# A change to a kernel

A Trainium2 kernel in Tile. Each change is traced through the code before it is run; then its result is given, and at the end why.

## The inputs

From the reference program:

~~~python
kernel_name = 'mk_adj_resnorm_d2_adj_256_4917a7'
_drawn_inputs = setup_inputs
def setup_inputs(seed: int = 0):
    np.random.seed(seed)
    _w = jnp.asarray
    def _rec_inputs():
        import jax
        import jax.numpy as jnp
        _gk = jax.random.key(seed)
        x = -0.0002928 + 1 * jax.random.normal(jax.random.fold_in(_gk, 1), (8, 2048, 256), jnp.float32)
        _a = jax.random.bernoulli(jax.random.fold_in(_gk, 2), 0.00390625, (2048, 2048))
        _a = jnp.logical_or(_a, jnp.swapaxes(_a, -1, -2))
        _a = jnp.logical_or(_a, jnp.eye(2048, dtype=bool))
        adj = _a.astype(jnp.int32)
        return x, adj
    x, adj = _rec_inputs()
    def _L0_gnn_setup():
        import jax, jax.numpy as jnp
        import numpy as np
        ALPHA = 0.2
        NEG_INF = -1000000000000.0
        key = jax.random.key(seed)
        k1, k2, k3, k4, k5 = jax.random.split(key, 5)
        B, N, C_in, C_out = (8, 2048, 256, 256)
        inp = jax.random.normal(k1, (B, N, C_in), dtype=jnp.float32)
        adj = jax.random.randint(k2, (N, N), 0, 2, dtype=jnp.int32)
        limit = 1.414 * np.sqrt(6.0 / (C_in + C_out))
        W1 = jax.random.uniform(k3, (C_in, C_out), jnp.float32, -limit, limit)
        W2 = jax.random.uniform(k4, (C_in, C_out), jnp.float32, -limit, limit)
        W3 = jax.random.uniform(k5, (C_in, C_out), jnp.float32, -limit, limit)
        return {'inp': inp, 'adj': adj, 'W1': W1, 'W2': W2, 'W3': W3}
    _L0_gnn_all = _L0_gnn_setup()
    _L0_gnn_in = {k: v for k, v in _L0_gnn_all.items() if k in ('W1', 'W2', 'W3', )}
    del _L0_gnn_all
    def _L1_gnn_setup():
        import jax, jax.numpy as jnp
        import numpy as np
        IN_DIM = 256
        OUT_DIM = 64
        NUM_HEADS = 4
        ALPHA = 0.2
        NEG_INF = -9000000000000000.0
        key = jax.random.key(seed)
        k1, k2, k3, k4 = jax.random.split(key, 4)
        B, N = (4, 2048)
        h = jax.random.normal(k1, (B, N, IN_DIM), dtype=jnp.float32)
        adj = jax.random.randint(k2, (N, N), 0, 2, dtype=jnp.int32)
        W = jax.random.normal(k3, (IN_DIM, NUM_HEADS * OUT_DIM), dtype=jnp.float32) * (1.0 / np.sqrt(IN_DIM))
        a = jax.random.normal(k4, (2 * OUT_DIM,), dtype=jnp.float32) * (1.0 / np.sqrt(2 * OUT_DIM))
        return {'h': h, 'adj': adj, 'W': W, 'a': a}
    _L1_gnn_all = _L1_gnn_setup()
    _L1_gnn_in = {k: v for k, v in _L1_gnn_all.items() if k in ('W', 'a', )}
    del _L1_gnn_all
    return {
        "x": x,
        "adj": adj,
        "L0_gnn_W1": _L0_gnn_in["W1"],
        "L0_gnn_W2": _L0_gnn_in["W2"],
        "L0_gnn_W3": _L0_gnn_in["W3"],
        "L1_gnn_W": _L1_gnn_in["W"],
        "L1_gnn_a": _L1_gnn_in["a"],
    }
def setup_inputs(seed=0):
    import zlib
    import numpy as np
    out = dict(_drawn_inputs(seed))
    spreads = {}
    factors = {}
    for name, (base, spread) in spreads.items():
        noise = np.random.default_rng([zlib.crc32(name.encode()), seed]).standard_normal(out[name].shape)
        drawn = base * np.exp(spread * noise) if base else spread * noise
        out[name] = jnp.asarray(drawn.astype(out[name].dtype))
    for name, factor in factors.items():
        out[name] = (out[name] * factor).astype(out[name].dtype)
    return out
~~~

## The kernel

This version passes the check below. Parts that the changes do not touch are left out, as marked.

~~~python
from collections import deque
from contextlib import ExitStack
import concourse.bass as bass
import concourse.tile as tile
from concourse import mybir
from concourse.bass import ts
from concourse.masks import make_identity
from concourse._compat import with_exitstack
F32 = mybir.dt.float32
BF16 = mybir.dt.bfloat16
I32 = mybir.dt.int32
I16 = mybir.dt.int16
I8 = mybir.dt.int8
AF = mybir.ActivationFunctionType
ALU = mybir.AluOpType
AX = mybir.AxisListType
PSUM = bass.MemoryType.PSUM
AT = bass.IndirectOffsetOnAxis
P = 128
ALPHA = 0.2
EPS = 1e-5
H = 4
D = 64
MASKED = -127.0
DOWN = 2.0**-60
UP = 2.0**60
LOWEST = -3.0e38
SLOTS = (38, 24, 23, 21, 20, 19, 19, 18, 17, 17, 16, 15, 15, 14, 13, 12)
CHUNK = 2
RING = 16
LEAD = 5
FAR = float(2**16)
class Weights:
    def __init__(self, nc, const, tmp, ps_tile, w1, w2, w3, wq, a, C, tag):
        KC = C // P
        self.ident = const.tile([P, P], F32, tag="ident", name=f"{tag}ident")
        make_identity(nc, self.ident)
        self.mhalf = const.tile([P, 1], F32, tag="mhalf", name=f"{tag}mhalf")
        nc.gpsimd.memset(self.mhalf, -0.5)
        self.w3 = const.tile([P, KC, C], F32, tag="w3", name=f"{tag}w3_sb")
        self.wqs = const.tile([P, KC, C + 2 * H], F32, tag="wqs", name=f"{tag}wqs")
        self.A = const.tile([P, KC, C], F32, tag="A", name=f"{tag}A")
        a_bc = const.tile([P, 2 * D], F32, tag="a_bc", name=f"{tag}a_bc")
        w12 = tmp.tile([P, 2, KC, C], F32, tag="t", name=f"{tag}w12")
# ... lines 45 to 49 left out
        self.of = nc, tmp, ps_tile, C, tag
    def products(self):
        nc, tmp, ps_tile, C, tag = self.of
        w12, a_bc = self.given
        KC = C // P
        wT = tmp.tile([P, 2, KC, C], F32, tag="t", name=f"{tag}wT")
# ... lines 56 to 75 left out
        for k in range(KC):
            for j in range(2):
                prod = tmp.tile([P, H, D], F32, tag="t", name=f"{tag}wa_{k}_{j}")
# ... lines 79 to 87 left out
    def rows_of(self, nc, const, j, C):
        self.wd = const.tile([P, C // P, P], F32, tag="wd", name="wd")
        nc.gpsimd.memset(self.wd, 0.0)
        for k in range(C // P):
            nc.vector.tensor_copy(
                self.wd[:, k, :].rearrange("p (h r) -> p h r", h=H)[:, :, 0],
                self.wqs[:, k, C + (1 - j) * H : C + (2 - j) * H],
            )
# ... lines 96 to 108 left out
):
    nc = tc.nc
    B, N, C = x.shape
    NT = N // P
    KC = C // P
    HB = B // 2
    HC = HB * C
    HG = HB * H
    HW = HC // 2
    CD = C + H
    QW = 2 * CD
    offs = [sum(SLOTS[:t]) for t in range(NT)]
    total = sum(SLOTS)
    const = ctx.enter_context(tc.tile_pool(name="const", bufs=1))
    ring = ctx.enter_context(tc.tile_pool(name="ring", bufs=RING))
    xop = ctx.enter_context(tc.tile_pool(name="xown", bufs=2))
    xrp = ctx.enter_context(tc.tile_pool(name="xres", bufs=3))
    gp = ctx.enter_context(tc.tile_pool(name="g", bufs=2))
    wp = ctx.enter_context(tc.tile_pool(name="wide", bufs=4))
    qp = ctx.enter_context(tc.tile_pool(name="q", bufs=1))
    hsp = ctx.enter_context(tc.tile_pool(name="hs", bufs=2))
    ep = ctx.enter_context(tc.tile_pool(name="e", bufs=3))
    sp = ctx.enter_context(tc.tile_pool(name="small", bufs=4))
    ps = ctx.enter_context(tc.tile_pool(name="ps", bufs=4, space=PSUM))
    psa = ctx.enter_context(tc.tile_pool(name="psa", bufs=4, space=PSUM))
    def ps_tile(name):
        return ps.tile([P, 512], F32, tag="ps", name=name)
    def acc_tile(name):
        return psa.tile([P, 512], F32, tag="acc", name=name)
    def ring_tile(name):
        return ring.tile([P, CHUNK * 2 * QW], F32, tag="ring", name=name)
    def wide_tile(name):
        return wp.tile([P, 2 * QW], F32, tag="t", name=name)
    def gather(dst, table, index):
        nc.gpsimd.indirect_dma_start(
            out=dst, out_offset=None, in_=table, in_offset=AT(ap=index, axis=0),
            bounds_check=table.shape[0] - 1, oob_is_err=False,
        )
    def scatter(group, table, index, src):
        nc.gpsimd.engine_nop()
        ins = nc.gpsimd.indirect_dma_start(
            out=table, out_offset=AT(ap=index, axis=0), in_=src, in_offset=None
        )
        tc.declare_no_dep(ins.ins, group=group, reason="no row is written twice")
        tc.add_to_no_dep_group(group, ins.ins)
# ... lines 154 to 157 left out
    own_d = [tc.dram_tile([N, HG], F32, name=f"own_{h}") for h in range(2)]
# ... lines 159 to 162 left out
    ident = w.ident
# ... lines 164 to 168 left out
    count = xrp.tile([P, N], I16, tag="xr", name="count")
    nc.gpsimd.iota(count, pattern=[[1, N]], base=1, channel_multiplier=0)
    ids = const.tile([P, NT], F32, tag="ids", name="ids")
    nc.gpsimd.iota(
        ids, pattern=[[P, NT]], base=0, channel_multiplier=1, allow_small_or_imprecise_dtypes=True
    )
    meta = hsp.tile([P, NT, 64], I32, tag="hs", name="meta")
    nc.gpsimd.memset(meta, 0)
    cap = const.tile([P, NT], F32, tag="cap", name="cap")
# ... lines 178 to 180 left out
    ones = const.tile([P, P], F32, tag="ones", name="ones")
    nc.gpsimd.memset(ones, 1.0)
    deg = const.tile([P, NT], F32, tag="deg", name="deg")
    junk = hsp.tile([P, N], BF16, tag="hs", name="junk")
    def numbered(v):
        nc.vector.scalar_tensor_tensor(v, v.bitcast(I32), 0.0, count, ALU.is_gt, ALU.mult)
# ... lines 187 to 194 left out
    key = const.tile([P, NT], F32, tag="key", name="key")
    nc.vector.scalar_tensor_tensor(key, deg, float(N), ids, ALU.mult, ALU.subtract)
    nkey = const.tile([P, NT], F32, tag="nkey", name="nkey")
# ... lines 198 to 210 left out
    rank = const.tile([P, NT], F32, tag="rank", name="rank")
    ranki = const.tile([P, NT], I32, tag="ranki", name="ranki")
    sign = const.tile([P, NT // 2], F32, tag="sign", name="sign")
# ... lines 214 to 234 left out
    metas = wp.tile([P, NT, 64], I32, tag="t", name="metas")
    nc.scalar.dma_start(metas, meta_d.rearrange("(t p) n -> p t n", p=P))
    order = const.tile([P, NT], I32, tag="order", name="order")
    nc.vector.tensor_copy(order, metas[:, :, 0])
    degs = const.tile([P, NT], F32, tag="degs", name="degs")
    nc.vector.tensor_copy(degs, metas[:, :, 1])
    orderR = const.tile([P, NT, 2], I32, tag="orderR", name="orderR")
    orderP = const.tile([P, NT, 2], I32, tag="orderP", name="orderP")
    half = const.tile([P, NT, 2], F32, tag="half", name="half")
    oidx = const.tile([P, 2, 2, NT, 2], I32, tag="oidx", name="oidx")
    idx = const.tile([P, total], I32, tag="idx", name="idx")
    idx2 = const.tile([P, 2, SLOTS[0]], I32, tag="idx2", name="idx2")
    neg = const.tile([P, total], F32, tag="neg", name="neg")
# ... lines 248 to 251 left out
    for r in range(2):
        nc.vector.tensor_scalar(half[:, 0, r : r + 1], ids[:, 0:1], 0.0, float(r), ALU.mult, ALU.add)
    meta_r = meta_d.rearrange("(t r p) n -> p t r n", r=2, p=64)
    for c in range(2):
        nc.scalar.dma_start(orderR[64 * c : 64 * c + 64], meta_r[:, :, :, 0])
    for r in range(2):
        nc.vector.tensor_copy(orderR[:, 0, r : r + 1], order[:, 0:1])
    nc.vector.scalar_tensor_tensor(orderP, orderR, 2.0, half, ALU.mult, ALU.add)
    setup.__exit__(None, None, None)
    ctx.enter_context(tc.manual_schedule(engines={mybir.EngineType.Pool}))
    def checks():
        worst = wide_tile("worst")[:, :P]
        nc.gpsimd.memset(worst, 0.0)
        bad = const.tile([P, 2 * NT], F32, tag="bad", name="bad")
# ... lines 266 to 272 left out
        most = const.tile([P, 1], F32, tag="most", name="most")
# ... lines 274 to 283 left out
    def layernorm(y, dst, name):
        st = sp.tile([P, HB, nc.vector.BN_STATS_DIM], F32, tag="st", name=f"st_{name}", bufs=2)
        mv = sp.tile([P, HB, nc.vector.BN_AGGR_DIM], F32, tag="mv", name=f"mv_{name}")
# ... lines 287 to 291 left out
        rstd = sp.tile([P, HB], F32, tag="rstd", name=f"rstd_{name}")
        nc.gpsimd.tensor_scalar_add(rstd, mv[:, :, 1], EPS)
        nc.gpsimd.tensor_tensor(rstd, rstd, w.mhalf.to_broadcast([P, HB]), ALU.pow)
        nmr = sp.tile([P, HB], F32, tag="nmr", name=f"nmr_{name}")
# ... lines 296 to 305 left out
    def transposed(src, name, dst):
        for i in range(2):
            pt = ps_tile(f"ps_t_{name}_{i}")
            for j in range(4):
                nc.tensor.transpose(pt[:, ts(j, P)], src[:, ts(4 * i + j, P)], ident)
            yield
            nc.scalar.copy(dst[:, ts(i, 512)], pt)
        yield
# ... lines 314 to 328 left out
    class Unit:
        def __init__(self, layer, h, t):
            self.layer, self.h, self.t = layer, h, t
            self.K = SLOTS[t]
            self.name = f"{layer}_{h}_{t}"
            wide = self.K <= RING * CHUNK * 3 // 4
            self.parts = [(0, HB, None)] if wide else [(2 * q, 2, q) for q in range(2)]
            self.chunks = [[] for _ in self.parts]
            self.p = [None] * len(self.parts)
            self.ready = False
    scored, tabled = [0], [0]
# ... lines 340 to 344 left out
    def chunk_job(u, i, c):
        b0, nb, q = u.parts[i]
        size = CHUNK * HB // nb
        n = min(size, u.K - c * size)
        r = ring_tile(f"s_{u.name}_{i}_{c}")
        table = (xg, qg)[u.layer][u.h]
        w_ = table.shape[1] * nb // HB
        rows = r[:, : size * w_].rearrange("p (s w) -> p s w", s=size)
        table = table[:, :] if q is None else table.rearrange("n (q c) -> (n q) c", q=2)
        for s in range(n):
            k = c * size + s
            o = offs[u.t] + k
            gather(rows[:, s, :], table, idx[:, o : o + 1] if q is None else idx2[:, q, k : k + 1])
        u.chunks[i].append((rows, n, clock[0]))
    def pump():
        while jobs and credits[0] > 0 and jobs[0][0]():
            credits[0] -= 1
            jobs.popleft()[1]()
    listed = [False] * NT
    loaded = {}
    def list_job(t):
        r = ring_tile(f"nb_{t}")[:, :N]
        if t in up[:3]:
            gather(r.bitcast(I32), adj, order[:, t : t + 1])
        else:
            gather(r, edges[:, :], order[:, t : t + 1])
        loaded[t] = r
    def neighbours(t):
        K, o = SLOTS[t], offs[t]
# ... lines 374 to 379 left out
        m = sp.tile([P, 40], F32, tag="m", name=f"m_{t}")
# ... lines 381 to 388 left out
        far = sp.tile([P, 40], F32, tag="far", name=f"far_{t}", bufs=2)[:, :K]
# ... lines 390 to 393 left out
        if t == 0:
            for q in range(2):
                nc.vector.tensor_scalar(
                    idx2[:, q, :], idx[:, :K], 2.0, float(q), ALU.mult, ALU.add
                )
        listed[t] = True
    def before0(u):
        xo = xop.tile([P, HC], F32, tag="xo", name=f"xo_{u.name}")
        gather(xo, xg[u.h][:, :], order[:, u.t : u.t + 1])
        u.xr = xrp.tile([P, 2, HW], F32, tag="xr", name=f"xr_{u.name}")
        if u.t == 0:
            nc.sync.dma_start(u.xr.rearrange("p r c -> p (r c)"), xo)
        else:
            for r in range(2):
                for c in range(2):
                    nc.sync.dma_start(
                        u.xr[64 * c : 64 * c + 64, r, :], xo[64 * r : 64 * r + 64, ts(c, HW)]
                    )
        for _ in range(4):
            yield
        xT = wide_tile(f"xT_{u.name}")
        yield from transposed(xo, f"x_{u.name}", xT)
        while scored[0] < u.index - 1:
            yield
        u.g = gp.tile([P, HC], F32, tag="g", name=f"g_{u.name}")
        yield from projected(
            xT, w.A, f"g_{u.name}", lambda i, pp: nc.scalar.copy(u.g[:, ts(i, 512)], pp)
        )
        u.ready = True
    def logits0(u):
        while not u.ready:
            yield 0
        for i, (b0, nb, q) in enumerate(u.parts):
            n, K, o = f"{u.name}_{i}", u.K, offs[u.t]
            size = CHUNK * HB // nb
            e = ep.tile([P, nb, K], F32, tag="e", name=f"e_{n}")
            for k in range(K):
                c, s = divmod(k, size)
                while len(u.chunks[i]) <= c:
                    yield 0
                while clock[0] < u.chunks[i][c][2] + 3:
                    yield 0
                rows = u.chunks[i][c][0]
                for b in range(nb):
                    jt = sp.tile([P, C], BF16, tag="j", name=f"j_{n}_{k}_{b}", bufs=1)
                    nc.vector.tensor_tensor_reduce(
                        out=jt,
                        in0=rows[:, s, ts(b, C)],
                        in1=u.g[:, ts(b0 + b, C)],
                        scale=1.0,
                        scalar=0.0,
                        op0=ALU.mult,
                        op1=ALU.add,
                        accum_out=e[:, b, k : k + 1],
                    )
                yield nb / HB
            p = e
            wide = [P, nb, K]
            nc.vector.scalar_tensor_tensor(p, e, ALPHA, e, ALU.mult, ALU.max)
            nc.vector.tensor_tensor(
                p, p, neg[:, o : o + K].unsqueeze(1).to_broadcast(wide), ALU.add
            )
            m = sp.tile([P, nb], F32, tag="m0", name=f"m0_{n}")
            nc.vector.tensor_reduce(m, p, AX.X, ALU.max)
            nc.vector.tensor_tensor(p, p, m.unsqueeze(2).to_broadcast(wide), ALU.subtract)
            nc.scalar.activation(p, p, AF.Exp)
            yield 0
            sm = sp.tile([P, nb], F32, tag="s0", name=f"s0_{n}")
            nc.vector.tensor_reduce(sm, p, AX.X, ALU.add)
            nc.vector.reciprocal(sm, sm)
            nc.vector.tensor_tensor(p, p, sm.unsqueeze(2).to_broadcast(wide), ALU.mult)
            u.p[i] = p
            yield 0
    def add_slot(u, acc, i, k, rows, s):
        b0, nb, q = u.parts[i]
        w_ = (C, CD)[u.layer]
        for c in range(nb // 2):
            for r in range(2):
                rr = slice(64 * r, 64 * r + 64)
                bank, part = (r, c) if q is None else (q, r)
                nc.tensor.matmul(
                    acc[bank][64 * part : 64 * part + 64, :],
                    lhsT=ident[rr, rr],
                    rhs=rows[rr, s, c * 2 * w_ : (c + 1) * 2 * w_].rearrange(
                        "p (j w) -> p j w", j=2
                    )[:, :, :C],
                    start=(k == 0),
                    stop=(k == u.K - 1),
                    tile_position=(64 * r, 64 * part),
                )
    def sums0(u):
        acc = None
        for i, (b0, nb, q) in enumerate(u.parts):
            while u.p[i] is None:
                yield 0
            size = CHUNK * HB // nb
            if acc is None:
                acc = [acc_tile(f"acc_{u.name}_{r}") for r in range(2)]
            for k in range(u.K):
                c, s = divmod(k, size)
                rows, n, _ = u.chunks[i][c]
                for b in range(nb):
                    v = rows[:, s, ts(b, C)]
                    nc.scalar.activation(v, v, AF.Copy, scale=u.p[i][:, b, k : k + 1])
                while evictions:
                    evictions.popleft()()
                add_slot(u, acc, i, k, rows, s)
                if s == n - 1:
                    credits[0] += 1
                yield nb / HB
        def evict():
            u.hs = hsp.tile([P, HC], F32, tag="hs", name=f"hs_{u.name}")
            for r in range(2):
                nc.scalar.copy(u.hs[:, ts(r, HW)], acc[r])
        evictions.append(evict)
    def after0(u):
        h, t, n = u.h, u.t, u.name
        while evictions:
            evictions.popleft()()
        hs = u.hs
        hT = wide_tile(f"hT_{n}")
        yield from transposed(hs, f"h_{n}", hT)
        y = wide_tile(f"y0_{n}")[:, :HC]
        def residual(i, pp):
            nc.vector.scalar_tensor_tensor(
                y[:, ts(i, 512)], pp, 0.0, u.xr[:, i, :], ALU.max, ALU.add
            )
        yield from projected(hT, w.w3, f"h_{n}", residual)
        yb = y.rearrange("p (b c) -> p b c", b=HB)
        yield from layernorm(yb, yb, n)
        nc.sync.dma_start(x1s[h][ts(t, P), :], y)
        x1T = wide_tile(f"x1T_{n}")
        yield from transposed(y, f"x1_{n}", x1T)
        qrow = qp.tile([P, 2, QW], F32, tag="q", name=f"q_{n}")
        so = sp.tile([P, 2, HG // 2], F32, tag="so", name=f"so_{n}", bufs=2)
        for i in range(HB):
            r, j = divmod(i, 2)
            pq = ps_tile(f"ps_q_{n}_{i}")
            for k in range(KC):
                nc.tensor.matmul(
                    pq[:, : C + 2 * H],
                    lhsT=x1T[:, ts(i * KC + k, P)],
                    rhs=w.wqs[:, k, :],
                    start=(k == 0),
                    stop=(k == KC - 1),
                )
            yield
            nc.scalar.copy(qrow[:, r, ts(j, CD)], pq[:, :CD])
            nc.vector.tensor_copy(so[:, r, ts(j, H)], pq[:, CD : CD + H])
        if t == 0:
            nc.sync.dma_start(own_d[h][ts(t, P), :], so.rearrange("p r g -> p (r g)"))
        else:
            for c in range(2):
                nc.sync.dma_start(
                    own_d[h][ts(t, P), ts(c, HG // 2)].rearrange("(r p) g -> p r g", r=2),
                    so[64 * c : 64 * c + 64],
                )
        def store():
            for r in range(2):
                scatter(
                    f"q{h}",
                    qg[h].rearrange("n (q c) -> (n q) c", q=2),
                    orderP[:, t, r : r + 1],
                    qrow[:, r, :],
                )
            tabled[0] += 1
        late.append((clock[0] + 8, store))
    def before1(u):
        h, t = u.h, u.t
        u.own = sp.tile([P, HG], F32, tag="own", name=f"own_{u.name}")
        nc.sync.dma_start(u.own, own_d[h][ts(t, P), :])
        u.ready = True
        yield
    def logits1(u):
        while not u.ready:
            yield 0
        K, o = u.K, offs[u.t]
        for i, (b0, nb, q) in enumerate(u.parts):
            n = f"{u.name}_{i}"
            size = CHUNK * HB // nb
            groups = nb * H
            wide = [P, K, groups]
            so = u.own[:, b0 * H : b0 * H + groups].rearrange("p (b g) -> p b g", b=nb)
            e = ep.tile(wide, F32, tag="e", name=f"e_{n}")
            for c in range(-(-K // size)):
                while len(u.chunks[i]) <= c:
                    yield 0
                while clock[0] < u.chunks[i][c][2] + 5:
                    yield 0
                rows, ns, _ = u.chunks[i][c]
                nc.vector.tensor_tensor(
                    e[:, c * size : c * size + ns, :].rearrange("p s (b g) -> p s b g", b=nb),
                    rows[:, :ns, :].rearrange("p s (b w) -> p s b w", b=nb)[:, :, :, C:],
                    so.unsqueeze(1).to_broadcast([P, ns, nb, H]),
                    ALU.add,
                )
                yield ns * nb / HB
            p = e
            nc.vector.scalar_tensor_tensor(p, e, ALPHA, e, ALU.mult, ALU.max)
            nc.vector.tensor_tensor(
                p, p, neg[:, o : o + K].unsqueeze(2).to_broadcast(wide), ALU.add
            )
            yield 0
            m = sp.tile([P, HG], F32, tag="m1", name=f"m1_{n}")[:, :groups]
            nc.vector.tensor_reduce(m, p.rearrange("p k c -> p c k"), AX.X, ALU.max)
            nc.vector.tensor_tensor(p, p, m.unsqueeze(1).to_broadcast(wide), ALU.subtract)
            nc.scalar.activation(p, p, AF.Exp)
            yield 0
            yield 0
            sm = sp.tile([P, HG], F32, tag="s1", name=f"s1_{n}")[:, :groups]
            nc.vector.tensor_reduce(sm, p.rearrange("p k c -> p c k"), AX.X, ALU.add)
            nc.vector.reciprocal(sm, sm)
            pw = ps_tile(f"p_{n}")[:, : K * groups].rearrange("p (k c) -> p k c", k=K)
            nc.vector.tensor_tensor(pw, p, sm.unsqueeze(1).to_broadcast(wide), ALU.mult)
            u.p[i] = pw
            yield 0
    def sums1(u):
        u.xr = xrp.tile([P, 2, HW], F32, tag="xr", name=f"xr_{u.name}")
        nc.sync.dma_start(u.xr.rearrange("p r c -> p (r c)"), x1s[u.h][ts(u.t, P), :])
        acc = None
        while evictions:
            evictions.popleft()()
        for i, (b0, nb, q) in enumerate(u.parts):
            while u.p[i] is None:
                yield 0
            size = CHUNK * HB // nb
            if acc is None:
                acc = [acc_tile(f"acc_{u.name}_{r}") for r in range(2)]
            for c in range(-(-u.K // size)):
                rows, n, _ = u.chunks[i][c]
                k0 = c * size
                v = rows[:, :n, :].rearrange("p s (b w) -> p (s b) w", b=nb)
                v = v[:, :, :C].rearrange("p a (g d) -> p a g d", d=D)
                pv = u.p[i][:, k0 : k0 + n, :].rearrange("p k (b g) -> p (k b) g", b=nb)
                nc.vector.tensor_tensor(
                    v, v, pv.unsqueeze(3).to_broadcast([P, n * nb, H, D]), ALU.mult
                )
                for s in range(n):
                    add_slot(u, acc, i, k0 + s, rows, s)
                    if s == n - 1:
                        credits[0] += 1
                    yield nb / HB
        u.acc = acc
    def after1(u):
        h, t, n = u.h, u.t, u.name
        ex = wide_tile(f"ex_{n}")[:, :HC]
        for r in range(2):
            nc.scalar.activation(ex[:, ts(r, HW)], u.acc[r], AF.Exp)
        nc.scalar.activation(ex, ex, AF.Relu, bias=ones[:, 0:1], scale=-1.0)
        yield
        yield
        y = u.xr.rearrange("p r c -> p (r c)")
        nc.vector.tensor_tensor(y, y, ex, ALU.subtract)
        yield
        for r in range(2):
            nc.vector.scalar_tensor_tensor(
                u.xr[:, r, :], u.acc[r], 0.0, u.xr[:, r, :], ALU.max, ALU.add
            )
        yield
        o = wide_tile(f"o_{n}")[:, :HC].rearrange("p (b c) -> p b c", b=HB)
        yield from layernorm(y.rearrange("p (b c) -> p b c", b=HB), o, n)
        for r in range(2):
            for j in range(2):
                scatter(
                    "out",
                    out.rearrange("b n c -> (b n) c"),
                    oidx[:, h, j, t, r : r + 1],
                    o[:, 2 * r + j, :],
                )
            yield
# ... lines 664 to 666 left out
    for j, u in enumerate(units):
# ... lines 668 to 673 left out
        for i, (b0, nb, q) in enumerate(u.parts):
            size = CHUNK * HB // nb
            for c in range(-(-u.K // size)):
# ... lines 677 to 684 left out
    before = (before0, before1)
    logits = (logits0, logits1)
    sums = (sums0, sums1)
    after = (after0, after1)
    ahead = [0.0]
    def all_logits():
        for u in units:
            yield from logits[u.layer](u)
            scored[0] += 1
    def finish(u):
        yield from after[u.layer](u)
# ... lines 696 to 698 left out
    def tick(limit):
        pump()
        while late and late[0][0] <= clock[0]:
            late.popleft()[1]()
        for _ in range(2):
            if ahead[0] < limit:
                ahead[0] += next(stream, 0)
        for queue in queues:
            for _ in range(min(len(queue), 2)):
                if queue and next(queue[0], queue) is queue:
                    queue.popleft()
        clock[0] += 1
# ... lines 711 to 749 left out
):
    nc = tc.nc
    B, N, C = x.shape
    NT = N // P
    KC = C // P
    NCH = N // 512
    const = ctx.enter_context(tc.tile_pool(name="gconst", bufs=1))
    maskp = ctx.enter_context(tc.tile_pool(name="gmask", bufs=1))
    xp = ctx.enter_context(tc.tile_pool(name="gxrow", bufs=NT))
    widep = ctx.enter_context(tc.tile_pool(name="gwide", bufs=2 * H))
    valp = ctx.enter_context(tc.tile_pool(name="gval", bufs=1))
    tp = ctx.enter_context(tc.tile_pool(name="gt", bufs=4))
    ptp = ctx.enter_context(tc.tile_pool(name="gpT", bufs=2))
    ep = ctx.enter_context(tc.tile_pool(name="gepi", bufs=2))
    sp = ctx.enter_context(tc.tile_pool(name="gsmall", bufs=8))
    ps = ctx.enter_context(tc.tile_pool(name="gps", bufs=3, space=PSUM))
    psa = ctx.enter_context(tc.tile_pool(name="gpsa", bufs=2, space=PSUM))
    def ps_tile(name):
        return ps.tile([P, 1024], F32, tag="ps", name=name)
    def wide_tile(name):
        return widep.tile([P, N], F32, tag="wide", name=name)
# ... lines 771 to 773 left out
    ident = w.ident
    mask = maskp.tile([P, NT, N], I8, tag="mask", name="gmask")
    for it in range(NT):
        t = tp.tile([P, N], I32, tag="t", name=f"gadj_{it}")
        nc.scalar.dma_start(t, adj[ts(it, P), :])
        nc.vector.tensor_scalar(mask[:, it, :], t, 0.0, MASKED, ALU.is_le, ALU.mult)
    def batch(b):
        xrows = []
        for it in range(NT):
            t = xp.tile([P, C], F32, tag="x", name=f"gx_{it}")
            nc.sync.dma_start(t, x[b, ts(it, P), :])
            xrows.append(t)
        def transpose_rows(dst, name):
            for g in range(NT // 4):
                pt = ps_tile(f"gps_x_{name}_{g}").rearrange("p (k n) -> p k n", k=KC)
                for j in range(4):
                    for k in range(KC):
                        nc.tensor.transpose(
                            pt[:, k, ts(j, P)], xrows[4 * g + j][:, ts(k, P)], ident
                        )
                nc.vector.tensor_copy(dst[0][:, ts(g, 512)], pt[:, 0, :])
                nc.scalar.copy(dst[1][:, ts(g, 512)], pt[:, 1, :])
        def transpose_p(t, name):
            pT = ptp.tile([P, NT, P], F32, tag="pT", name=f"gpT_{name}")
            for half in range(2):
                pt = ps_tile(f"gps_t_{name}_{half}").rearrange("p (j n) -> p j n", n=P)
                for j in range(8):
                    nc.tensor.transpose(pt[:, j, :], t[:, ts(half * 8 + j, P)], ident)
                nc.scalar.copy(pT[:, ts(half, 8), :], pt)
            return pT
        def masked_max(t, it, name):
            mx = sp.tile([P, 1], F32, tag="mx", name=f"gmx_{name}")
# ... lines 806 to 815 left out
            nm = sp.tile([P, 1], F32, tag="nm", name=f"gnm_{name}")
            nc.vector.tensor_scalar_mul(nm, mx, -1.0)
            return nm
        def layernorm(y, dst, name):
            st = sp.tile([P, nc.vector.BN_STATS_DIM], F32, tag="st", name=f"gst_{name}")
            nc.vector.bn_stats(st, y)
            mv = sp.tile([P, nc.vector.BN_AGGR_DIM], F32, tag="mv", name=f"gmv_{name}")
            nc.vector.bn_aggr(mv, st)
            rstd = sp.tile([P, 1], F32, tag="rstd", name=f"grstd_{name}")
            nc.gpsimd.tensor_scalar_add(rstd, mv[:, 1:2], EPS)
            nc.gpsimd.tensor_tensor(rstd, rstd, w.mhalf, ALU.pow)
            nc.vector.tensor_scalar(dst, y, mv[:, 0:1], rstd, ALU.subtract, ALU.mult)
# ... lines 828 to 843 left out
        h3 = valp.tile([P, NT, C], F32, tag="val", name="gh3")
# ... lines 845 to 856 left out
        for it in range(NT):
            t = tp.tile([P, N], F32, tag="t", name=f"gt0_{it}")
# ... lines 859 to 872 left out
            sm = sp.tile([P, 1], F32, tag="sm0", name=f"gsm0_{it}")
            nc.scalar.activation(t, t, AF.Exp, bias=nm, accum_out=sm)
            pT = transpose_p(t, f"0_{it}")
            acc = psa.tile([P, 512], F32, tag="acc", name=f"gacc0_{it}")[:, :C]
# ... lines 877 to 880 left out
            rs = sp.tile([P, 1], F32, tag="rs0", name=f"grs0_{it}")
            nc.vector.reciprocal(rs, sm)
            u = ep.tile([P, C], F32, tag="u", name=f"gu0_{it}")
            nc.scalar.activation(u, acc, AF.Relu, scale=rs)
            y = ep.tile([P, C], F32, tag="y", name=f"gy0_{it}")
# ... lines 886 to 889 left out
        dT = tp.tile([P, N], F32, tag="t", name="gdT")
# ... lines 891 to 902 left out
        q = valp.tile([P, NT, C], F32, tag="val", name="gq")
        s = sp.tile([P, NT, H], F32, tag="s", name="gs", bufs=1)
# ... lines 905 to 925 left out
        for it in range(NT):
            sm = sp.tile([P, H], F32, tag="sm1", name=f"gsm1_{it}")
            acc = psa.tile([P, 512], F32, tag="acc", name=f"gacc1_{it}")[:, :C]
            for h in range(H):
                t = tp.tile([P, N], F32, tag="t", name=f"gt1_{it}_{h}")
# ... lines 931 to 944 left out
            rs = sp.tile([P, H], F32, tag="rs1", name=f"grs1_{it}")
            nc.vector.reciprocal(rs, sm)
            u = ep.tile([P, C], F32, tag="u", name=f"gu1_{it}")
# ... lines 948 to 953 left out
            n = ep.tile([P, C], F32, tag="n", name=f"gn_{it}")
            nc.vector.tensor_scalar_min(n, u, 0.0)
            nc.scalar.activation(n, n, AF.Exp)
            y = ep.tile([P, C], F32, tag="y", name=f"gy1_{it}")
# ... lines 958 to 975 left out
):
    nc = tc.nc
    flagp = ctx.enter_context(tc.tile_pool(name="flag", bufs=1))
    flag = flagp.tile([1, 1], I32, tag="flag", name="flag")
# ... lines 980 to 985 left out
_INS = ["x", "adj", "L0_gnn_W1", "L0_gnn_W2", "L0_gnn_W3", "L1_gnn_W", "L1_gnn_a"]
def kernel(**inputs):
# ... lines 988 to 994 left out
    for name in _INS:
        v = _np.ascontiguousarray(inputs[name])
        arrays[f"in_{name}_dram"] = v
        args.append(
            nc.dram_tensor(
# ... lines 1000 to 1002 left out
    shape = tuple(inputs["x"].shape)
    args.append(nc.dram_tensor("out_0_dram", shape, F32, kind="ExternalOutput").ap())
# ... lines 1005 to 1009 left out
~~~

## The check

Each version is built for the chip and then run in the instruction-level simulator with its race detector on. The run must end, and the outputs must be finite and agree with the reference within bounds. A version can fail by a data race, a semaphore race, a deadlock, NaN or inf, wrong values, a read of memory that it has not written, or a refusal by the build. The simulator fills memory that was never written with NaN and refuses most reads of bytes that still belong to an earlier tile. Tile gives a tile its slot at its first write; tiles of one tag take their slots in the order in which the code first writes them, while other ready work may be reordered; a deadlock over slots is found when the kernel is built.

## Change 1, to the kernel above

~~~diff
--- before.py
+++ after.py
@@ -243,19 +243,14 @@
     half = const.tile([P, NT, 2], F32, tag="half", name="half")
     oidx = const.tile([P, 2, 2, NT, 2], I32, tag="oidx", name="oidx")
     idx = const.tile([P, total], I32, tag="idx", name="idx")
-    idx2 = const.tile([P, 2, SLOTS[0]], I32, tag="idx2", name="idx2")
     neg = const.tile([P, total], F32, tag="neg", name="neg")
     nc.vector.tensor_scalar(
         half.rearrange("p t r -> p (t r)"),
         ids[:, 0:1].to_broadcast([P, 2 * NT]), 63.5, None, ALU.is_gt,
     )
-    for r in range(2):
-        nc.vector.tensor_scalar(half[:, 0, r : r + 1], ids[:, 0:1], 0.0, float(r), ALU.mult, ALU.add)
     meta_r = meta_d.rearrange("(t r p) n -> p t r n", r=2, p=64)
     for c in range(2):
         nc.scalar.dma_start(orderR[64 * c : 64 * c + 64], meta_r[:, :, :, 0])
-    for r in range(2):
-        nc.vector.tensor_copy(orderR[:, 0, r : r + 1], order[:, 0:1])
     nc.vector.scalar_tensor_tensor(orderP, orderR, 2.0, half, ALU.mult, ALU.add)
     setup.__exit__(None, None, None)
     ctx.enter_context(tc.manual_schedule(engines={mybir.EngineType.Pool}))
@@ -331,10 +326,11 @@
             self.layer, self.h, self.t = layer, h, t
             self.K = SLOTS[t]
             self.name = f"{layer}_{h}_{t}"
-            wide = self.K <= RING * CHUNK * 3 // 4
-            self.parts = [(0, HB, None)] if wide else [(2 * q, 2, q) for q in range(2)]
+            n = self.K if self.K <= RING * CHUNK * 3 // 4 else -(-self.K // 2)
+            self.parts = [(k, min(n, self.K - k)) for k in range(0, self.K, n)]
             self.chunks = [[] for _ in self.parts]
             self.p = [None] * len(self.parts)
+            self.m, self.s = [], []
             self.ready = False
     scored, tabled = [0], [0]
     evictions = deque()
@@ -343,18 +339,14 @@
     credits = [RING]
     jobs = deque()
     def chunk_job(u, i, c):
-        b0, nb, q = u.parts[i]
-        size = CHUNK * HB // nb
-        n = min(size, u.K - c * size)
+        k0, K = u.parts[i]
+        n = min(CHUNK, K - c * CHUNK)
         r = ring_tile(f"s_{u.name}_{i}_{c}")
         table = (xg, qg)[u.layer][u.h]
-        w_ = table.shape[1] * nb // HB
-        rows = r[:, : size * w_].rearrange("p (s w) -> p s w", s=size)
-        table = table[:, :] if q is None else table.rearrange("n (q c) -> (n q) c", q=2)
+        rows = r[:, : CHUNK * table.shape[1]].rearrange("p (s w) -> p s w", s=CHUNK)
         for s in range(n):
-            k = c * size + s
-            o = offs[u.t] + k
-            gather(rows[:, s, :], table, idx[:, o : o + 1] if q is None else idx2[:, q, k : k + 1])
+            o = offs[u.t] + k0 + c * CHUNK + s
+            gather(rows[:, s, :], table[:, :], idx[:, o : o + 1])
         u.chunks[i].append((rows, n, clock[0]))
     def pump():
         while jobs and credits[0] > 0 and jobs[0][0]():
@@ -391,24 +383,16 @@
         nc.vector.scalar_tensor_tensor(
             idx[:, o : o + K], m[:, :K], 1.0, far, ALU.subtract, ALU.add
         )
-        if t == 0:
-            for q in range(2):
-                nc.vector.tensor_scalar(
-                    idx2[:, q, :], idx[:, :K], 2.0, float(q), ALU.mult, ALU.add
-                )
         listed[t] = True
     def before0(u):
         xo = xop.tile([P, HC], F32, tag="xo", name=f"xo_{u.name}")
         gather(xo, xg[u.h][:, :], order[:, u.t : u.t + 1])
         u.xr = xrp.tile([P, 2, HW], F32, tag="xr", name=f"xr_{u.name}")
-        if u.t == 0:
-            nc.sync.dma_start(u.xr.rearrange("p r c -> p (r c)"), xo)
-        else:
-            for r in range(2):
-                for c in range(2):
-                    nc.sync.dma_start(
-                        u.xr[64 * c : 64 * c + 64, r, :], xo[64 * r : 64 * r + 64, ts(c, HW)]
-                    )
+        for r in range(2):
+            for c in range(2):
+                nc.sync.dma_start(
+                    u.xr[64 * c : 64 * c + 64, r, :], xo[64 * r : 64 * r + 64, ts(c, HW)]
+                )
         for _ in range(4):
             yield
         xT = wide_tile(f"xT_{u.name}")
@@ -423,88 +407,127 @@
     def logits0(u):
         while not u.ready:
             yield 0
-        for i, (b0, nb, q) in enumerate(u.parts):
-            n, K, o = f"{u.name}_{i}", u.K, offs[u.t]
-            size = CHUNK * HB // nb
-            e = ep.tile([P, nb, K], F32, tag="e", name=f"e_{n}")
+        for i, (k0, K) in enumerate(u.parts):
+            n, o = f"{u.name}_{i}", offs[u.t] + k0
+            e = ep.tile([P, HB, K], F32, tag="e", name=f"e_{n}")
             for k in range(K):
-                c, s = divmod(k, size)
+                c, s = divmod(k, CHUNK)
                 while len(u.chunks[i]) <= c:
                     yield 0
                 while clock[0] < u.chunks[i][c][2] + 3:
                     yield 0
                 rows = u.chunks[i][c][0]
-                for b in range(nb):
+                for b in range(HB):
                     jt = sp.tile([P, C], BF16, tag="j", name=f"j_{n}_{k}_{b}", bufs=1)
                     nc.vector.tensor_tensor_reduce(
                         out=jt,
                         in0=rows[:, s, ts(b, C)],
-                        in1=u.g[:, ts(b0 + b, C)],
+                        in1=u.g[:, ts(b, C)],
                         scale=1.0,
                         scalar=0.0,
                         op0=ALU.mult,
                         op1=ALU.add,
                         accum_out=e[:, b, k : k + 1],
                     )
-                yield nb / HB
+                yield 1
             p = e
-            wide = [P, nb, K]
+            wide = [P, HB, K]
             nc.vector.scalar_tensor_tensor(p, e, ALPHA, e, ALU.mult, ALU.max)
             nc.vector.tensor_tensor(
                 p, p, neg[:, o : o + K].unsqueeze(1).to_broadcast(wide), ALU.add
             )
-            m = sp.tile([P, nb], F32, tag="m0", name=f"m0_{n}")
+            m = sp.tile([P, HG], F32, tag="m1", name=f"m_{n}")[:, :HB]
             nc.vector.tensor_reduce(m, p, AX.X, ALU.max)
             nc.vector.tensor_tensor(p, p, m.unsqueeze(2).to_broadcast(wide), ALU.subtract)
             nc.scalar.activation(p, p, AF.Exp)
             yield 0
-            sm = sp.tile([P, nb], F32, tag="s0", name=f"s0_{n}")
+            sm = sp.tile([P, HG], F32, tag="s1", name=f"s_{n}")[:, :HB]
             nc.vector.tensor_reduce(sm, p, AX.X, ALU.add)
-            nc.vector.reciprocal(sm, sm)
-            nc.vector.tensor_tensor(p, p, sm.unsqueeze(2).to_broadcast(wide), ALU.mult)
+            if len(u.parts) == 1:
+                nc.vector.reciprocal(sm, sm)
+                nc.vector.tensor_tensor(p, p, sm.unsqueeze(2).to_broadcast(wide), ALU.mult)
+            u.m.append(m)
+            u.s.append(sm)
             u.p[i] = p
             yield 0
-    def add_slot(u, acc, i, k, rows, s):
-        b0, nb, q = u.parts[i]
+    def shares(u, G):
+        f = sp.tile([P, 2, HG], F32, tag="f", name=f"f_{u.name}", bufs=1)[:, :, :G]
+        top = sp.tile([P, HG], F32, tag="top", name=f"top_{u.name}", bufs=1)[:, :G]
+        nc.vector.tensor_tensor(top, u.m[0], u.m[1], ALU.max)
+        for i in range(2):
+            nc.vector.tensor_tensor(f[:, i, :], u.m[i], top, ALU.subtract)
+        nc.scalar.activation(f, f, AF.Exp)
+        for i in range(2):
+            nc.vector.tensor_tensor(u.s[i], u.s[i], f[:, i, :], ALU.mult)
+        nc.vector.tensor_tensor(top, u.s[0], u.s[1], ALU.add)
+        nc.vector.reciprocal(top, top)
+        nc.vector.tensor_tensor(f, f, top.unsqueeze(1).to_broadcast([P, 2, G]), ALU.mult)
+        fs = sp.tile([P, 2, 2, HG // 2], F32, tag="fs", name=f"fs_{u.name}", bufs=1)
+        fs = fs[:, :, :, : G // 2]
+        for r in range(2):
+            rr = slice(64 * r, 64 * r + 64)
+            pf = ps_tile(f"ps_f_{u.name}_{r}")[:, :G].rearrange("p (i g) -> p i g", i=2)
+            for c in range(2):
+                nc.tensor.matmul(
+                    pf[64 * c : 64 * c + 64],
+                    lhsT=ident[rr, rr],
+                    rhs=f[rr, :, ts(c, G // 2)],
+                    start=True,
+                    stop=True,
+                    tile_position=(64 * r, 64 * c),
+                )
+            nc.vector.tensor_copy(fs[:, :, r, :], pf)
+        return fs
+    def add_slot(u, acc, k, K, rows, s):
         w_ = (C, CD)[u.layer]
-        for c in range(nb // 2):
+        for c in range(2):
             for r in range(2):
                 rr = slice(64 * r, 64 * r + 64)
-                bank, part = (r, c) if q is None else (q, r)
                 nc.tensor.matmul(
-                    acc[bank][64 * part : 64 * part + 64, :],
+                    acc[r][64 * c : 64 * c + 64, :],
                     lhsT=ident[rr, rr],
                     rhs=rows[rr, s, c * 2 * w_ : (c + 1) * 2 * w_].rearrange(
                         "p (j w) -> p j w", j=2
                     )[:, :, :C],
                     start=(k == 0),
-                    stop=(k == u.K - 1),
-                    tile_position=(64 * r, 64 * part),
+                    stop=(k == K - 1),
+                    tile_position=(64 * r, 64 * c),
                 )
     def sums0(u):
-        acc = None
-        for i, (b0, nb, q) in enumerate(u.parts):
+        accs = []
+        for i, (k0, K) in enumerate(u.parts):
             while u.p[i] is None:
                 yield 0
-            size = CHUNK * HB // nb
-            if acc is None:
-                acc = [acc_tile(f"acc_{u.name}_{r}") for r in range(2)]
-            for k in range(u.K):
-                c, s = divmod(k, size)
+            acc = [acc_tile(f"acc_{u.name}_{i}_{r}") for r in range(2)]
+            for k in range(K):
+                c, s = divmod(k, CHUNK)
                 rows, n, _ = u.chunks[i][c]
-                for b in range(nb):
+                for b in range(HB):
                     v = rows[:, s, ts(b, C)]
                     nc.scalar.activation(v, v, AF.Copy, scale=u.p[i][:, b, k : k + 1])
                 while evictions:
                     evictions.popleft()()
-                add_slot(u, acc, i, k, rows, s)
+                add_slot(u, acc, k, K, rows, s)
                 if s == n - 1:
                     credits[0] += 1
-                yield nb / HB
+                yield 1
+            accs.append(acc)
         def evict():
             u.hs = hsp.tile([P, HC], F32, tag="hs", name=f"hs_{u.name}")
+            if len(accs) == 1:
+                for r in range(2):
+                    nc.scalar.copy(u.hs[:, ts(r, HW)], accs[0][r])
+                return
+            fs = shares(u, HB)
             for r in range(2):
-                nc.scalar.copy(u.hs[:, ts(r, HW)], acc[r])
+                for j in range(2):
+                    v = u.hs[:, ts(2 * r + j, C)]
+                    nc.scalar.activation(
+                        v, accs[0][r][:, ts(j, C)], AF.Copy, scale=fs[:, 0, r, j : j + 1]
+                    )
+                    nc.vector.scalar_tensor_tensor(
+                        v, accs[1][r][:, ts(j, C)], fs[:, 1, r, j : j + 1], v, ALU.mult, ALU.add
+                    )
         evictions.append(evict)
     def after0(u):
         h, t, n = u.h, u.t, u.name
@@ -540,14 +563,11 @@
             yield
             nc.scalar.copy(qrow[:, r, ts(j, CD)], pq[:, :CD])
             nc.vector.tensor_copy(so[:, r, ts(j, H)], pq[:, CD : CD + H])
-        if t == 0:
-            nc.sync.dma_start(own_d[h][ts(t, P), :], so.rearrange("p r g -> p (r g)"))
-        else:
-            for c in range(2):
-                nc.sync.dma_start(
-                    own_d[h][ts(t, P), ts(c, HG // 2)].rearrange("(r p) g -> p r g", r=2),
-                    so[64 * c : 64 * c + 64],
-                )
+        for c in range(2):
+            nc.sync.dma_start(
+                own_d[h][ts(t, P), ts(c, HG // 2)].rearrange("(r p) g -> p r g", r=2),
+                so[64 * c : 64 * c + 64],
+            )
         def store():
             for r in range(2):
                 scatter(
@@ -567,78 +587,94 @@
     def logits1(u):
         while not u.ready:
             yield 0
-        K, o = u.K, offs[u.t]
-        for i, (b0, nb, q) in enumerate(u.parts):
-            n = f"{u.name}_{i}"
-            size = CHUNK * HB // nb
-            groups = nb * H
-            wide = [P, K, groups]
-            so = u.own[:, b0 * H : b0 * H + groups].rearrange("p (b g) -> p b g", b=nb)
+        for i, (k0, K) in enumerate(u.parts):
+            n, o = f"{u.name}_{i}", offs[u.t] + k0
+            wide = [P, K, HG]
+            so = u.own.rearrange("p (b g) -> p b g", b=HB)
             e = ep.tile(wide, F32, tag="e", name=f"e_{n}")
-            for c in range(-(-K // size)):
+            for c in range(-(-K // CHUNK)):
                 while len(u.chunks[i]) <= c:
                     yield 0
                 while clock[0] < u.chunks[i][c][2] + 5:
                     yield 0
                 rows, ns, _ = u.chunks[i][c]
                 nc.vector.tensor_tensor(
-                    e[:, c * size : c * size + ns, :].rearrange("p s (b g) -> p s b g", b=nb),
-                    rows[:, :ns, :].rearrange("p s (b w) -> p s b w", b=nb)[:, :, :, C:],
-                    so.unsqueeze(1).to_broadcast([P, ns, nb, H]),
+                    e[:, c * CHUNK : c * CHUNK + ns, :].rearrange("p s (b g) -> p s b g", b=HB),
+                    rows[:, :ns, :].rearrange("p s (b w) -> p s b w", b=HB)[:, :, :, C:],
+                    so.unsqueeze(1).to_broadcast([P, ns, HB, H]),
                     ALU.add,
                 )
-                yield ns * nb / HB
+                yield ns
             p = e
             nc.vector.scalar_tensor_tensor(p, e, ALPHA, e, ALU.mult, ALU.max)
             nc.vector.tensor_tensor(
                 p, p, neg[:, o : o + K].unsqueeze(2).to_broadcast(wide), ALU.add
             )
             yield 0
-            m = sp.tile([P, HG], F32, tag="m1", name=f"m1_{n}")[:, :groups]
+            m = sp.tile([P, HG], F32, tag="m1", name=f"m1_{n}")
             nc.vector.tensor_reduce(m, p.rearrange("p k c -> p c k"), AX.X, ALU.max)
             nc.vector.tensor_tensor(p, p, m.unsqueeze(1).to_broadcast(wide), ALU.subtract)
             nc.scalar.activation(p, p, AF.Exp)
             yield 0
             yield 0
-            sm = sp.tile([P, HG], F32, tag="s1", name=f"s1_{n}")[:, :groups]
+            pw = ps_tile(f"p_{n}")[:, : K * HG].rearrange("p (k c) -> p k c", k=K)
+            sm = sp.tile([P, HG], F32, tag="s1", name=f"s1_{n}")
             nc.vector.tensor_reduce(sm, p.rearrange("p k c -> p c k"), AX.X, ALU.add)
-            nc.vector.reciprocal(sm, sm)
-            pw = ps_tile(f"p_{n}")[:, : K * groups].rearrange("p (k c) -> p k c", k=K)
-            nc.vector.tensor_tensor(pw, p, sm.unsqueeze(1).to_broadcast(wide), ALU.mult)
+            if len(u.parts) == 1:
+                nc.vector.reciprocal(sm, sm)
+                nc.vector.tensor_tensor(pw, p, sm.unsqueeze(1).to_broadcast(wide), ALU.mult)
+            else:
+                nc.vector.tensor_copy(pw, p)
+            u.m.append(m)
+            u.s.append(sm)
             u.p[i] = pw
             yield 0
     def sums1(u):
         u.xr = xrp.tile([P, 2, HW], F32, tag="xr", name=f"xr_{u.name}")
         nc.sync.dma_start(u.xr.rearrange("p r c -> p (r c)"), x1s[u.h][ts(u.t, P), :])
-        acc = None
         while evictions:
             evictions.popleft()()
-        for i, (b0, nb, q) in enumerate(u.parts):
+        u.accs = []
+        for i, (k0, K) in enumerate(u.parts):
             while u.p[i] is None:
                 yield 0
-            size = CHUNK * HB // nb
-            if acc is None:
-                acc = [acc_tile(f"acc_{u.name}_{r}") for r in range(2)]
-            for c in range(-(-u.K // size)):
+            acc = [acc_tile(f"acc_{u.name}_{i}_{r}") for r in range(2)]
+            for c in range(-(-K // CHUNK)):
                 rows, n, _ = u.chunks[i][c]
-                k0 = c * size
-                v = rows[:, :n, :].rearrange("p s (b w) -> p (s b) w", b=nb)
+                v = rows[:, :n, :].rearrange("p s (b w) -> p (s b) w", b=HB)
                 v = v[:, :, :C].rearrange("p a (g d) -> p a g d", d=D)
-                pv = u.p[i][:, k0 : k0 + n, :].rearrange("p k (b g) -> p (k b) g", b=nb)
+                pv = u.p[i][:, c * CHUNK : c * CHUNK + n, :]
+                pv = pv.rearrange("p k (b g) -> p (k b) g", b=HB)
                 nc.vector.tensor_tensor(
-                    v, v, pv.unsqueeze(3).to_broadcast([P, n * nb, H, D]), ALU.mult
+                    v, v, pv.unsqueeze(3).to_broadcast([P, n * HB, H, D]), ALU.mult
                 )
                 for s in range(n):
-                    add_slot(u, acc, i, k0 + s, rows, s)
+                    add_slot(u, acc, c * CHUNK + s, K, rows, s)
                     if s == n - 1:
                         credits[0] += 1
-                    yield nb / HB
-        u.acc = acc
+                    yield 1
+            u.accs.append(acc)
     def after1(u):
         h, t, n = u.h, u.t, u.name
+        v = u.accs[0]
+        if len(u.accs) == 2:
+            fs = shares(u, HG)
+            v = wide_tile(f"v_{n}")[:, :HC]
+            v = [v[:, ts(r, HW)] for r in range(2)]
+            v2 = wide_tile(f"v2_{n}")[:, :HC]
+            for r in range(2):
+                for i, d in ((0, v[r]), (1, v2[:, ts(r, HW)])):
+                    nc.vector.tensor_tensor(
+                        d.rearrange("p (a d) -> p a d", d=D),
+                        u.accs[i][r].rearrange("p (a d) -> p a d", d=D),
+                        fs[:, i, r, :].unsqueeze(2).to_broadcast([P, HG // 2, D]),
+                        ALU.mult,
+                    )
+                nc.vector.tensor_tensor(v[r], v[r], v2[:, ts(r, HW)], ALU.add)
+            yield
         ex = wide_tile(f"ex_{n}")[:, :HC]
         for r in range(2):
-            nc.scalar.activation(ex[:, ts(r, HW)], u.acc[r], AF.Exp)
+            nc.scalar.activation(ex[:, ts(r, HW)], v[r], AF.Exp)
         nc.scalar.activation(ex, ex, AF.Relu, bias=ones[:, 0:1], scale=-1.0)
         yield
         yield
@@ -647,7 +683,7 @@
         yield
         for r in range(2):
             nc.vector.scalar_tensor_tensor(
-                u.xr[:, r, :], u.acc[r], 0.0, u.xr[:, r, :], ALU.max, ALU.add
+                u.xr[:, r, :], v[r], 0.0, u.xr[:, r, :], ALU.max, ALU.add
             )
         yield
         o = wide_tile(f"o_{n}")[:, :HC].rearrange("p (b c) -> p b c", b=HB)
@@ -671,9 +707,8 @@
         elif j + 2 < NT:
             t = up[j + 2]
             jobs.append((lambda: True, lambda t=t: list_job(t)))
-        for i, (b0, nb, q) in enumerate(u.parts):
-            size = CHUNK * HB // nb
-            for c in range(-(-u.K // size)):
+        for i, (k0, K) in enumerate(u.parts):
+            for c in range(-(-K // CHUNK)):
                 jobs.append(
                     (
                         lambda u=u: listed[u.t] and (u.layer == 0 or tabled[0] >= NT * (u.h + 1)),
~~~

### Trace

1. The diff, hunk by hunk.
- Setup: `idx2` goes; the t=0 overrides of `half` and `orderR` go; `orderP` is then uniform.
- `Unit`: parts become slot ranges `(k0, K)`; lists `m`, `s` are added.
- `chunk_job`: full-width rows, `CHUNK` slots per `ring` tile, index `idx[:, offs+k0+...]`.
- `neighbours` loses the `idx2` writes; `before0` uses four block DMAs into `xr` for every t.
- `logits0`: `e` is [P, HB, K]; tags `m0`/`s0` become `m1`/`s1`; two-part units stay unnormalised.
- New `shares`: tags `f`, `top`, `fs` (bufs 1), two `ps` tiles, four matmuls.
- `add_slot`: bank r, partitions 64c; `start`/`stop` per part.
- `sums0`: two `acc` tiles per part; `evict` merges with `fs`.
- `after0`: `own_d` block store for every t.
- `logits1`, `sums1`, `after1`: the same; `pw` in `ps`; new wide tiles `v`, `v2`.
- Job list: chunk count per part.

2. Sizes. HB=4, HC=1024, HG=16, HW=512, CD=260, QW=520. The threshold is 16·2·3//4=24. Only t=0 (K=38) splits: n=19, parts (0,19) and (19,19), ten chunks each, the last with n=1. A ring tile holds 2080 floats; layer 1 uses 2×1040, layer 0 uses 2×1024. Indices for t=0 run 0..18 and 19..37, for both `idx` and `neg`. The largest `pw` is 24·16=384 of 512 columns; t=0 takes 304. `e` for t=0 is 304 floats, under 384.

3. Layout for t=0 in the accumulators. `add_slot` writes `acc[r][64c+p]` from rows 64r+p, batches 2c+j. So bank r, partition 64c+p, column block j is node 64r+p, batch 2c+j. `before0` writes `xr[64c+p, r, :] = xo[64r+p, ts(c, HW)]`, the same map. The `own_d` store puts `so[64c+p, r]` in row 64r+p, columns `ts(c, 8)`, giving natural order for `logits1`. `orderP` is 2·order[64r+p] + (partition>63): the `(n q)` row for half c. All columns of `half` are written by the `is_gt` line, and all of `orderR` by the two DMAs.

4. `oidx` feeds the final scatter, and the lines that write it are left out. It is declared beside `orderR` and `half`, and the diff holds no hunk for it. If it derives from those two, it follows the new map; a separate t=0 case would misplace rows. The printed lines show no such case.

5. `shares` arithmetic. f_i = exp(m_i − top) / (s_0·e_0 + s_1·e_1), per node in natural partitions. Can a fully masked part give NaN? The value of `neg` is set in the left-out lines of `neighbours`. With a finite value, `p − m` is finite, s≥1, and exp(m_1 − top) goes to 0, which removes the part. The top part contributes s·1≥1, so the reciprocal is finite. Slots of part 1 whose index is out of range are skipped by the gather (`oob_is_err=False`) and keep what the ring slot held. The part-1 weights there can now be 1 instead of 0; the sum stays finite for finite stale data and is then scaled by 0.

6. `shares` layout. For G=4, `pf` is [P, 2, 2]; `pf[64c+p, i, g] = f[64r+p, i, 2c+g]`, so `fs[:, i, r, j]` scales batch 2c+j of node 64r+p. That matches `accs[i][r][:, ts(j, C)]`. For G=16, g = j·4+head, eight blocks of 64 columns over 512, matching `"p (a d) -> p a d"`. Both c write all G columns, so the `tensor_copy` reads only written PSUM.

7. PSUM banks. The Trainium skill's PSUM page warns that different row tiles may not write one bank together, and that `first_mm` clears bits over bank × quadrants written. In `shares` each r has its own `ps` tile, and c=0, 1 take partitions 0–63 and 64–127: disjoint quadrants. In `add_slot` bank r is fed by row tile r alone, and each part starts on fresh tiles with `k == 0`. Each new VectorE op has at most one PSUM tensor input, such as `accs[1][r]` with SBUF `v` or `u.accs[i][r]` with SBUF `fs`. `tensor_copy(pw, p)` writes fp32. All SBUF operands of the new VectorE ops start at partition 0. ScalarE reads `accs[0]` while VectorE reads `accs[1]`: separate banks.

8. Ring credits. Part 0 takes ten slots, part 1 six more. `sums0` for part 0 waits only on `u.p[0]`, and returns a credit at `s == n - 1`, including the one-slot chunk c=9. Part 1's last four chunks then issue. No cycle forms.

9. `acc` slots, four in all, layer 0. Unit t=0 takes A0, A1 for part 0 while the previous unit's two are live; that eviction is popped at k=0 before `add_slot`. Part 1 takes two more: four live. The next unit pops `evict` before its first `add_slot`, so the readers of all four precede its first write on TensorE. `evict` needs `ps` slots; `transposed` and `after0` hold a `ps` tile across one `yield`, and at most a few generators advance, against four slots. Does TensorE block on `pf` behind a reader stuck after the merge? It would need all four slots held with their readers issued later. While no layer-1 `pw` is held, this needs four suspended generators at once; the driver is left out.

10. `acc` and `ps` in layer 1. The previous unit's accumulators are read in `after1`, which runs from the queues during part 0's 19 ticks, before part 1 writes. For t=0 the next unit's first `add_slot` needs a slot freed by `after1`'s first step. That step holds `shares` and all accumulator reads before its first `yield`. If the driver issued the next `add_slot` before that step, its write would wait for a slot; the `shares` matmuls need not queue behind it on TensorE, since only Pool is in `manual_schedule`. `sums1` yields 1 per slot, and `tick` advances the queues once each time. With `up` ascending in degree, t=0 ends each group of 16 in layer 0. The pf tiles need one free `ps` slot at a time; t=0's `pw` tiles are released by then. The deciding lines are left out.

11. Tags `m1`/`s1`, four slots. t=0's two tiles now live until `shares`. Later units write in order, and each takes a free slot; m[0]'s slot is passed over while it is held. Run-ahead is bounded by 16 credits, at least six chunks a unit, and by `limit`; `evict` fires at the next unit's k=0, before it returns credits. At most two later units can finish logits, so four slots would suffice even if those units' tiles were still held. Wide tiles in `after1`: `v`, `v2`, `ex`, `o` make four of four, and `v2` is released before `ex` is written.

12. Space. `idx2` (304 B), `m0` and `s0` go; `f`, `top`, `fs` add 128+64+128 B. The growth is about nil.

13. Weighing. Layout, indices, banks and operands close on printed lines. No fault is certain. The riskiest new access is the `shares` matmul in `after1` with all four `acc` slots live. A slot deadlock remains the leading possible fault, then `oidx`. The forecast is a pass.

Verdict before the run: it passes the check (chance of passing: 62 in 100).

### Result

The version passed the check. It also gave the right result on a Trainium2 chip.

## Why change 1 passed

A near version failed with a data race:

~~~text
PsumBankConflict: PSUM bank conflict (core 0): PE WRITE(ps_f_0_0_0_9127) and the earlier PE WRITE(ps_f_0_0_0_9127) both use PSUM bank 2, partitions 0-31, and nothing orders them: the earlier instruction is PE instruction #2006 and engine PE is only synchronized with PE instructions through #1945. PSUM collision: two Tensor Engine matmuls from different row tiles (stationary operands at SBUF partitions 0 and 64, tiling mode 64x64) write the same PSUM bank quadrant (partitions 0-63 and 0-63) without ordering. The PE array runs different row tiles of one tiling mode concurrently; on trn2 this is NRT error 1004 (PSUM_COLLISION) at 4 or more fp32 columns per matmul and silently wrong sums at 1-2  [cut]
~~~

From that version to this one:

~~~diff
--- before.py
+++ after.py
@@ -463,10 +463,12 @@
         nc.vector.reciprocal(top, top)
         nc.vector.tensor_tensor(f, f, top.unsqueeze(1).to_broadcast([P, 2, G]), ALU.mult)
-        pf = ps_tile(f"ps_f_{u.name}")[:, : 2 * G].rearrange("p (i r g) -> p i r g", i=2, r=2)
-        for c in range(2):
-            for r in range(2):
-                rr = slice(64 * r, 64 * r + 64)
+        fs = sp.tile([P, 2, 2, HG // 2], F32, tag="fs", name=f"fs_{u.name}", bufs=1)
+        fs = fs[:, :, :, : G // 2]
+        for r in range(2):
+            rr = slice(64 * r, 64 * r + 64)
+            pf = ps_tile(f"ps_f_{u.name}_{r}")[:, :G].rearrange("p (i g) -> p i g", i=2)
+            for c in range(2):
                 nc.tensor.matmul(
-                    pf[64 * c : 64 * c + 64, :, r, :],
+                    pf[64 * c : 64 * c + 64],
                     lhsT=ident[rr, rr],
                     rhs=f[rr, :, ts(c, G // 2)],
@@ -475,7 +477,5 @@
                     tile_position=(64 * r, 64 * c),
                 )
-        fs = sp.tile([P, 2, 2, HG // 2], F32, tag="fs", name=f"fs_{u.name}", bufs=1)
-        fs = fs[:, :, :, : G // 2]
-        nc.vector.tensor_copy(fs, pf)
+            nc.vector.tensor_copy(fs[:, :, r, :], pf)
         return fs
     def add_slot(u, acc, k, K, rows, s):
~~~

The riskiest new TensorE access is the partition shuffle in `shares`. Its matmuls use `lhsT=ident[rr, rr]` with `tile_position=(64 * r, 64 * c)`, so r=0 and r=1 are different row tiles, and for one c both write partitions 64c to 64c+63. The Trainium skill's page "PSUM — Partial Sum Buffer" states that two TensorE writes from different row tiles of one tiling mode into one bank × quadrant collide; the message agrees, for writes "without ordering".

The near version allocated one tile, `ps_tile(f"ps_f_{u.name}")`, and wrote `pf[64 * c : 64 * c + 64, :, r, :]`. At c=0 the r=0 and r=1 matmuls follow each other in one bank. The message names that pair: two writes of `ps_f_0_0_0_9127`, bank 2, stationary operands at partitions 0 and 64, both on partitions 0-63. Distinct columns did not help.

This version calls `ps_tile(f"ps_f_{u.name}_{r}")` inside the r loop, so each [P, 512] fp32 tile, one whole bank, is written by one row tile. If r=1 gets the slot r=0 used, its write waits for r=0's `tensor_copy`. The two c matmuls cover partitions 0-63 and 64-127, disjoint quadrants, so `start=True` clears nothing of the other. `add_slot` keeps the same rule through `acc[r]`. The chip run gave the right result.

The trace in hindsight. Step 7 decided it: one `ps` tile per r, disjoint quadrants per c. Step 11's "`v2` is released before `ex` is written" holds in the order of the code, where both adds that read `v2` stand before the first write of `ex`. At run time the printed lines do not promise it, since the r=0 write of `ex` needs only `v[0]`; by the step's own count the four tiles fit four slots, so nothing rests on it. Step 10 is false in "`tick` advances the queues once each time": the line `for _ in range(min(len(queue), 2)):` advances the head of a queue up to twice when it holds two or more generators, which only brings that queue forward. Step 13 named `acc` slots as the chief danger of the `shares` matmul; the near run shows the bank. Steps 4, 5, 9, 10 and 11 rested on left-out lines (`oidx`, `neg`, the driver, `up`). The result settles the slot deadlock, `oidx` and the masked-part doubts for these inputs.

To carry over. When a change adds matmuls whose `tile_position` row differs, check that no two row tiles write the same PSUM bank and quadrant without ordering. Different columns of one tile do not separate them; one PSUM tile per row tile does.
